# A change to a kernel

A Trainium2 kernel in raw Bass. Each change is traced through the code before it is run; then its result is given, and at the end why.

## The inputs

From the reference program:

~~~python
kernel_name = 'mk_conv_seq_d4_conv_nhwc384_r4_611aa4'
~~~

The reference program's inputs, by name, type and shape:

~~~text
x: float32 [4, 32, 32, 96]
L0_conv_sin: float32 [32, 32, 8]
L0_conv_cos: float32 [32, 32, 8]
L0_conv_mask: float32 [12, 1024, 1024]
L0_conv_pos_w: float32 [3, 3, 1, 96]
L0_conv_pos_b: float32 [96]
L0_conv_ln1_g: float32 [96]
L0_conv_ln1_b: float32 [96]
L0_conv_q_w: float32 [96, 96]
L0_conv_q_b: float32 [96]
L0_conv_k_w: float32 [96, 96]
L0_conv_k_b: float32 [96]
L0_conv_v_w: float32 [96, 96]
L0_conv_v_b: float32 [96]
L0_conv_lepe_w: float32 [5, 5, 1, 96]
L0_conv_lepe_b: float32 [96]
L0_conv_out_w: float32 [96, 96]
L0_conv_out_b: float32 [96]
L0_conv_ln2_g: float32 [96]
L0_conv_ln2_b: float32 [96]
L0_conv_fc1_w: float32 [96, 384]
L0_conv_fc1_b: float32 [384]
L0_conv_fc2_w: float32 [384, 96]
L0_conv_fc2_b: float32 [96]
L0_conv_dw_w: float32 [3, 3, 1, 384]
L0_conv_dw_b: float32 [384]
L1_conv_ln_g: float32 [96]
L1_conv_ln_b: float32 [96]
L1_conv_w_in: float32 [384, 96]
L1_conv_w_out: float32 [96, 192]
L1_conv_f_wih_fw: float32 [288, 192]
L1_conv_f_whh_fw: float32 [288, 96]
L1_conv_f_bih_fw: float32 [288]
L1_conv_f_bhh_fw: float32 [288]
L1_conv_f_wih_rv: float32 [288, 192]
L1_conv_f_whh_rv: float32 [288, 96]
L1_conv_f_bih_rv: float32 [288]
L1_conv_f_bhh_rv: float32 [288]
L1_conv_b_wih_fw: float32 [288, 192]
L1_conv_b_whh_fw: float32 [288, 96]
L1_conv_b_bih_fw: float32 [288]
L1_conv_b_bhh_fw: float32 [288]
L1_conv_b_wih_rv: float32 [288, 192]
L1_conv_b_whh_rv: float32 [288, 96]
L1_conv_b_bih_rv: float32 [288]
L1_conv_b_bhh_rv: float32 [288]
L2_conv_n1_g: float32 [96]
L2_conv_n1_b: float32 [96]
L2_conv_w_in: float32 [96, 192]
L2_conv_b_in: float32 [192]
L2_conv_k_conv: float32 [3, 3, 1, 192]
L2_conv_on_g: float32 [192]
L2_conv_on_b: float32 [192]
L2_conv_w_out: float32 [192, 96]
L2_conv_b_out: float32 [96]
L2_conv_n2_g: float32 [96]
L2_conv_n2_b: float32 [96]
L2_conv_w1: float32 [96, 384]
L2_conv_b1: float32 [384]
L2_conv_w2: float32 [384, 96]
L2_conv_b2: float32 [96]
L3_conv_n1_g: float32 [96]
L3_conv_n1_b: float32 [96]
L3_conv_w_in: float32 [96, 192]
L3_conv_b_in: float32 [192]
L3_conv_k_conv: float32 [3, 3, 1, 192]
L3_conv_on_g: float32 [192]
L3_conv_on_b: float32 [192]
L3_conv_w_out: float32 [192, 96]
L3_conv_b_out: float32 [96]
L3_conv_n2_g: float32 [96]
L3_conv_n2_b: float32 [96]
L3_conv_w1: float32 [96, 384]
L3_conv_b1: float32 [384]
L3_conv_w2: float32 [384, 96]
L3_conv_b2: float32 [96]
~~~

## The kernel

This version passes the check below. Parts that the changes do not touch are left out, as marked.

~~~python
import concourse.bass as bass
from concourse import mybir
from concourse.alu_op_type import AluOpType as ALU
from contextlib import ExitStack, contextmanager
F = mybir.dt.float32
BF = mybir.dt.bfloat16
H16 = mybir.dt.float16
ACT = mybir.ActivationFunctionType
AX = mybir.AxisListType
NB = 4
HH = 32
L = HH * HH
N = NB * L
C = 96
# ... lines 15 to 18 left out
BANK = 512
def cols(b):
    return slice(b * L, (b + 1) * L)
# ... lines 22 to 47 left out
def border(padded, width):
    _, _, rows, columns = padded.shape
    inner = slice(width, rows - width)
    return [padded[:, :, 0:width, :], padded[:, :, rows - width:rows, :],
            padded[:, :, inner, 0:width], padded[:, :, inner, columns - width:columns]]
def layernorm(nc, tag, src, dst, gain, bias, means, eps, beside=None, extra=None):
    average, collect, spread = means
    blocks = L // 128
    with ExitStack() as ctx:
# ... lines 57 to 61 left out
        parts = [sb(f"parts{i}", [128, 128], BF) for i in range(2)]
        mean = [ctx.enter_context(nc.psum_tensor(f"{tag}_mean{i}", [C, L], F)) for i in range(2)]
        factor = ctx.enter_context(nc.psum_tensor(f"{tag}_factor", [C, L], F))
        factor = [factor, mean[0], mean[1], factor]
        var = ctx.enter_context(nc.psum_tensor(f"{tag}_var", [128, BANK], F))
        mean_ok, centered, squared, var_ok, rooted, inverted, split, spread_ok, scaled = map(
# ... lines 68 to 75 left out
        def _(pe):
# ... lines 77 to 91 left out
            def spread_out(b):
# ... lines 93 to 97 left out
                for j in range(blocks):
                    mm = pe.matmul(factor[b][:, j * 128:(j + 1) * 128], spread[:, j, 0:C], parts[b % 2][:, :],
                                   start=(j % 4 == 0), stop=True, skip_group_check=True)
# ... lines 101 to 118 left out
        def _(ve):
# ... lines 120 to 122 left out
            def invert(b):
                inv, to = inverse[b % 2], parts[b % 2]
# ... lines 125 to 127 left out
                ve.tensor_scalar(to[:, :], inv[:, :], 1.0, None, ALU.mult).then_inc(split, 1)
                ve.wait_ge(split, 4 * b + 1)
                ve.tensor_tensor(inv[64:128, :], inv[64:128, :], to[64:128, :], ALU.subtract).then_inc(split, 1)
                ve.wait_ge(split, 4 * b + 2)
                ve.tensor_scalar(to[64:128, :], inv[64:128, :], 1.0, None, ALU.mult).then_inc(split, 1)
                ve.wait_ge(split, 4 * b + 3)
                ve.tensor_tensor(to[96:128, :], inv[96:128, :], to[96:128, :], ALU.subtract).then_inc(split, 1)
            def scale(b):
# ... lines 136 to 144 left out
            scale(0)
            invert(2)
            scale(1)
            invert(3)
            scale(2)
            if extra:
                extra.add_folded(ve)
            scale(3)
# ... lines 153 to 182 left out
def project(nc, tag, sources, weight, tiles, rows, finish, engine, beside=None):
    ring = 4
    with ExitStack() as ctx:
        product = [ctx.enter_context(nc.psum_tensor(f"{tag}_product{k}", [128, L], F)) for k in range(ring)]
# ... lines 187 to 211 left out
def depthwise(nc, tag, jobs, size, on_tensor, batch=tuple(range(NB)), ident=None, beside=None):
    work = [(k, b, half) for k in range(len(jobs)) for b in batch for half in range(2)]
    own, shared = work[:len(work) - on_tensor], work[len(work) - on_tensor:]
# ... lines 215 to 217 left out
    with ExitStack() as ctx:
        sem = lambda name: ctx.enter_context(semaphore(nc, f"{tag}_{name}"))
        tap_done, ident_ok, diag_ok, summed, taken = map(sem, ("tap_done", "ident", "diag", "summed", "taken"))
# ... lines 221 to 224 left out
        out_ps = [ctx.enter_context(nc.psum_tensor(f"{tag}_sum{i}", [P, BANK], F)) for i in range(8)]
        block = ctx.enter_context(nc.Block())
        HALF = HH // 2
        part = lambda t, b, rows: t[:, cols(b)].rearrange("p (y x) -> p y x", y=HH)[:, 0:rows]
# ... lines 229 to 238 left out
        def _(act):
            if not made:
                act.wait_ge(ident_ok, 2)
            for k in diag_jobs:
                for tap in range(T_):
                    act.activation(diag[k][:, tap, :], ident[:, :], ACT.Identity,
                                   scale=jobs[k][1][:, tap:tap + 1]).then_inc(diag_ok, 1)
# ... lines 246 to 269 left out
        def _(ve):
            done = 0
            for k in range(len(jobs)):
                padded, taps, bias, addend, out = jobs[k]
                images = [(b, HALF * sum((k, b, half) in own for half in range(2))) for b in batch]
                images = [(b, rows) for b, rows in images if rows]
                for tap in range(T_):
                    dy, dx = tap // size, tap % size
                    for b, rows in images:
                        window = padded[:, b, dy:dy + rows, dx:dx + HH]
                        dst = part(out, b, rows)
# ... lines 281 to 284 left out
                        elif tap == 0:
                            ve.scalar_tensor_tensor(dst, window, taps[:, 0:1], part(addend, b, rows), ALU.mult,
# ... lines 287 to 292 left out
                if bias is not None and addend is not None:
                    for b, rows in images:
                        ve.wait_ge(tap_done, done - len(images) + 1)
                        dst = part(out, b, rows)
# ... lines 297 to 300 left out
NG = 3
T = 16
NC = L // T
GC = 2 * NB
# ... lines 305 to 307 left out
def gate_tiles(nc, ctx):
    sb = lambda n, shape, dt=F: ctx.enter_context(nc.sbuf_tensor("g_" + n, shape, dt, side="right"))
    return dict(w_out=sb("w_out", [C, 2, C]), w_in=sb("w_in", [C, 4 * C]),
                wi=sb("wi", [C + 2, 2, 2, ND * NG, 128], H16), wp=sb("wp", [C + 1, 2, ND * NG, 128], H16),
                unscale=sb("unscale", [C, 2]), of_x=sb("of_x", [C + 2, 1], mybir.dt.int32))
def gate_loads(nc, ctx, d, gates):
    raw = lambda n, rows: ctx.enter_context(nc.sbuf_tensor("g_" + n, [rows, ND * NG, C], F))
    gates.update(wih=[raw(f"wih{k}", GATE_ROWS[k]) for k in range(2)], whh=raw("whh", C + 1),
                 loaded=ctx.enter_context(semaphore(nc, "g_loaded")))
    return [(gates["wih"][0][:, :, :], d["L1_wih"][0:C]), (gates["wih"][1][:, :, :], d["L1_wih"][C:2 * C + 2]),
            (gates["whh"][:, :, :], d["L1_whh"]), (gates["w_in"][:, :], d["L1_w_in"]),
            (gates["w_out"][:, :, :], d["L1_w_out"].rearrange("(s p) c -> p s c", p=C))]
GATE_LOADS = 5
def down_and_gates(nc, tag, x, h, w, gates):
# ... lines 322 to 324 left out
    wi, wp, unscale, of_x, wih, whh, w_in = (gates[n] for n in ("wi", "wp", "unscale", "of_x", "wih", "whh", "w_in"))
    recycle(nc)
    with ExitStack() as c:
        tmp = lambda n, s, dt=F: c.enter_context(nc.sbuf_tensor("g_" + n, s, dt))
        sem = lambda n: c.enter_context(semaphore(nc, f"g_{n}"))
        magnitude = [tmp(f"magnitude{k}", [C + 2, ND * NG, C]) for k in range(2)]
# ... lines 331 to 336 left out
        scale, negated = tmp("scale", [C + 2, 1], I32), tmp("negated", [C + 2, 1])
        of_wih, of_wih_negated = tmp("of_wih", [C + 2, 1]), tmp("of_wih_negated", [C + 2, 1])
        ring = 3
        product = [c.enter_context(nc.psum_tensor(f"{tag}_product{k}", [C, L], F)) for k in range(ring)]
        in_rows, small = (c.enter_context(nc.psum_tensor(f"g_{n}", s, F))
# ... lines 342 to 344 left out
        ident_ok, absolute, magnitude_read, reached, bounded, reduced, turned, picked, sent, high = map(
            sem, ("ident_ok", "absolute", "magnitude_read", "reached", "bounded", "reduced", "turned", "picked", "sent",
                  "high"))
        guarded, floored, widest, divided, scaled_by, whh_scaled, wih_scaled, part0 = map(
# ... lines 349 to 352 left out
        def _(po):
# ... lines 354 to 360 left out
            po.memset(wp[:, :, :, C:128], 0.0)
        @block.scalar
        def _(act):
            act.wait_ge(gates["loaded"], 16 * GATE_LOADS)
            act.activation(gain_size[:, :], gates["gain"][:, :], ACT.Abs).then_inc(absolute, 1)
            act.activation(offset_size[:, :], gates["offset"][:, :], ACT.Abs).then_inc(absolute, 1)
# ... lines 367 to 372 left out
            act.activation(wp[:, 0, :, 0:C], whole, ACT.Copy).then_inc(high, 1)
# ... lines 374 to 377 left out
        def _(pe):
            for b in range(NB):
                if b >= ring:
                    pe.wait_ge(taken, b - ring + 1)
                for k in range(2):
# ... lines 383 to 388 left out
                    if b == 0 and k == 0:
                        pe.wait_ge(reached, 1)
                        for m in range(2):
                            mm = pe.matmul(bound[:, m:m + 1], w_in_size[:, m * C:(m + 1) * C], reach[:, :],
                                           start=(m == 0), stop=True, skip_group_check=True)
# ... lines 394 to 404 left out
        def _(ve):
# ... lines 406 to 442 left out
            ve.tensor_scalar(scale[:, :], divisor[:, :].bitcast(I32), -1.0, (254 + 14) * E23, ALU.mult,
# ... lines 444 to 447 left out
            by = scale[:, :].bitcast(F)
# ... lines 449 to 452 left out
                                    ALU.mult).then_inc(scaled_by, 1)
            ve.wait_ge(scaled_by, 4)
            of_gate = lambda t: t.rearrange("p (d g) c -> p d g c", g=NG)
            keep_way, update = of_gate(whole), of_gate(whole)[:, :, 1, :]
            ve.tensor_scalar(keep_way[:, :, 0, :], keep_way[:, :, 0, :], by[0:C + 1], None, ALU.mult)
            ve.tensor_scalar(keep_way[:, :, 2, :], keep_way[:, :, 2, :], by[0:C + 1], None, ALU.mult)
            ve.tensor_scalar(update, update, negated[0:C + 1, :], None, ALU.mult).then_inc(whh_scaled, 1)
            for k in range(2):
                of = of_gate(wih[k][:, :, :])
                for g, factor in ((0, of_wih), (1, of_wih_negated), (2, of_wih)):
                    op = ve.tensor_scalar(of[:, :, g, :], of[:, :, g, :], factor[0:K[k], :], None, ALU.mult)
                op.then_inc(wih_scaled, 1)
            add(1)
            ve.wait_ge(high, 1)
            ve.tensor_tensor(wp[:, 1, :, 0:C], whole, wp[:, 0, :, 0:C], ALU.subtract)
            add(2)
            for k in range(2):
                ve.wait_ge(part0, k + 1)
                ve.tensor_tensor(wi[0:K[k], k, 1, :, 0:C], wih[k][:, :, :], wi[0:K[k], k, 0, :, 0:C], ALU.subtract)
            add(3)
def gru_phase(nc, inner, Y, wi, wp, unscale, ema):
    with ExitStack() as c:
        def sb(n, s, d=F): return c.enter_context(nc.sbuf_tensor("g_" + n, s, d))
        def sem(n): return c.enter_context(semaphore(nc, "g_" + n))
        hp = [sb(f"hp{u}", [97, GC, 2], H16) for u in range(2)]
        gates = [sb(f"gates{u}", [C, GC, 6]) for u in range(2)]
        e1 = [sb(f"e1{u}", [C, GC, 2]) for u in range(2)]
        hs = [sb(f"hs{u}", [C, 2, GC, 2]) for u in range(2)]
        zr_bank = {(u, k): c.enter_context(nc.psum_tensor(f"g_zr{u}{k}", [128, 2, 2, NB, 2 * T], F))
                   for u in range(2) for k in range(2)}
        n_bank = {(u, k): c.enter_context(nc.psum_tensor(f"g_n{u}{k}", [128, 4, 2 * NB, T], F))
                  for u in range(2) for k in range(2)}
        tn = {uk: t[0:C, 3].rearrange("p c t -> p (c t)")[:, 0:GC * 3].rearrange("p (c e) -> p c e", e=3)
# ... lines 486 to 493 stand in the diff
                   for uk, t in n_bank.items()}
        column = lambda u, t: t if u == 0 else T - 1 - t
        def projections(pe, chunk, items):
            k = chunk % 2
            for d, g, half, i in items:
                u, K, (px, pw) = d // 2, (96, 98)[half], PRODUCTS[i]
                at = T + chunk * T if u == 0 else L - chunk * T
                o = n_terms[u, k][:, (d % 2) * NB:(d % 2 + 1) * NB, 2, :] if g == 2 else \
                    zr_bank[u, k][:, 1 - g, d % 2, :, 0:T]
                x = inner[0:K, half, px, :, at:at + T]
                first = d % 2 == 0 and half == 0 and g != 1 and i == 0
                pe.matmul(o, wi[0:K, half, pw, d * NG + g, :], x, start=first, stop=False, skip_group_check=True)
        items = [(d, g, half, i) for d in range(ND) for g in range(NG) for half in range(2)
                 for i in range(len(PRODUCTS))]
        @block.tensor
        def _(pe):
            pe.wait_ge(init, 4)
            projections(pe, 0, items)
            for s in range(L):
                chunk, t = divmod(s, T)
                k = chunk % 2
                for u in range(2):
                    at = column(u, t)
                    for e, ok, parts in ((1, h1_ok, 2), (0, h2_ok, 1)):
                        pe.wait_ge(ok[u], s + 1)
                        for g in range(2):
                            for d in range(2):
                                for part in range(parts):
                                    mm = pe.matmul(zr_bank[u, k][:, 1 - g, d, :, at],
                                                   wp[0:97, part, (2 * u + d) * NG + g, :],
                                                   hp[u][0:97, d * NB:(d + 1) * NB, e], start=False,
                                                   stop=(e == 0), skip_group_check=True)
                    mm.then_inc(zr_mm[u], 1)
                    for d in range(2):
                        for part in range(2):
                            mm = pe.matmul(n_terms[u, k][:, d * NB:(d + 1) * NB, 0:2, at],
# ... lines 530 to 536 stand in the diff
                                    items[q * len(items) // (2 * T):(q + 1) * len(items) // (2 * T)])
        @block.vector
        def _(ve):
            for u in range(2):
                ve.memset(gates[u][:, :, :], 0.0).then_inc(init, 1)
                ve.wait_ge(init, 2 * u + 1)
                ve.memset(gates[u][:, :, 2:3], 1.0)
                ve.memset(hp[u][0:96, :, :], 0.0)
                ve.memset(hp[u][96:97, :, 1], 1.0)
                ve.memset(hp[u][96:97, :, 0], 0.0)
                ve.memset(hs[u][:, :, :, :], 0.0).then_inc(init, 1)
            ve.wait_ge(init, 4)
# ... lines 549 to 564 stand in the diff
                ve.wait_ge(n_and_zh[u], 2 * s + 2)
                keep = flat(gates[u][:, :, 0:6:3])
                ve.tensor_tensor_scan(flat(hp[u][0:C]), keep, flat(e1[u][:, :, :]), 0.0, ALU.mult,
                                      ALU.subtract).then_inc(h1_ok[u], 1)
                ve.tensor_tensor_scan(flat(hs[u][:, t % 2]), keep, flat(e1[u][:, :, :]), 0.0, ALU.mult,
                                      ALU.subtract).then_inc(h_ok[u], 1)
            def low_part(u, t, s):
                ve.wait_ge(h_ok[u], s + 1)
                ve.tensor_tensor(hp[u][0:C, :, 0], hs[u][:, t % 2, :, 1], hp[u][0:C, :, 1],
                                 ALU.subtract).then_inc(h2_ok[u], 1)
            for s in range(L):
                chunk, t = divmod(s, T)
                k = chunk % 2
                before_n(0, k, t, s)
                z_times_h(0, t, s)
                new_h(0, t, s)
                before_n(1, k, t, s)
                low_part(0, t, s)
                z_times_h(1, t, s)
                new_h(1, t, s)
                low_part(1, t, s)
        @block.scalar
        def _(act):
            to_gate, to_tanh = act.alloc_register("g_to_gate"), act.alloc_register("g_to_tanh")
            act.reg_load(to_gate, unscale[0:1, 0:1].bitcast(mybir.dt.int32))
            act.reg_load(to_tanh, unscale[0:1, 1:2].bitcast(mybir.dt.int32))
            act.preload_act_table(ACT.Sigmoid)
            for s in range(L):
                chunk, t = divmod(s, T)
                k = chunk % 2
# ... lines 595 to 602 stand in the diff
        @block.gpsimd
        def _(po):
            yv = Y[:, :, :].rearrange("p d (b t) -> p d b t", b=NB)
            for s in range(L):
                for u in range(2):
                    po.wait_ge(h_ok[u], s + 1)
                    if u:
                        po.sem_inc(seen, 1)
                    h = hs[u][:, s % 2, :, 1].rearrange("p (d b) -> p d b", d=2)
# ... lines 612 to 622 stand in the diff
LAG = 2
BESIDE = (0, 1, 2, 3)
OTHER_TAPS = [tap for tap in range(25) if tap != 12]
def attention(nc, mask, first_masks, first_mask_in, q_rows, k_rows, v_tokens, o_parts, first_parts, first_parts_in,
              vpad, lepe, lepe_w):
    with ExitStack() as ctx:
        sb = lambda name, shape, dt=F: ctx.enter_context(nc.sbuf_tensor("a_" + name, shape, dt))
        sem = lambda name: ctx.enter_context(semaphore(nc, "a_" + name))
        masks = [first_masks, [sb(f"mask1{c}", [128, L]) for c in range(4)]]
        qs = [sb(f"q{i}", [KR, BANK], BF) for i in range(2)]
        ks = [sb(f"k{i}", [KR, L], BF) for i in range(2)]
        vs = [sb(f"v{i}", [128, 8, 32]) for i in range(2)]
        negated = [sb(f"negated{i}", [128, L]) for i in range(4)]
        negmax = [sb(f"negmax{i}", [128, 1]) for i in range(4)]
        probs = [sb(f"probs{i}", [128, L]) for i in range(2)]
        probs_t = [sb(f"probs_t{i}", [128, 8, BANK]) for i in range(2)]
        o_sb = [sb(f"o_sb{i}", [128, BANK]) for i in range(2)]
        ident = sb("ident", [128, 128])
        term = sb("term", [C, HH, HH])
        convolved = sem("convolved")
        scores = [ctx.enter_context(nc.psum_tensor(f"a_scores{i}", [128, L], F)) for i in range(2)]
        turned = [ctx.enter_context(nc.psum_tensor(f"a_turned{i}", [128, 4, 128], F)) for i in range(3)]
        o_ps = ctx.enter_context(nc.psum_tensor("a_o", [128, BANK], F))
        def turned_bank(half, m):
            return turned[m % 2] if half == 0 else turned[2]
        qk_in = [sem(f"qk_in{i}") for i in range(2)]
# ... lines 649 to 665 left out
        def _(sp):
            def body(h, first, last):
                for half in range(2):
                    for b in range(NB):
                        p = b % 2
                        g = h * GROUPS_PER_HEAD + half * NB + b
                        if not (first and half == 0 and b < 2):
                            sp.wait_ge(scored, 4 * (g - 1))
                        one = slice(h, h + 1) if isinstance(h, int) else bass.ds(h, 1)
                        k = k_rows[b, one].rearrange("o c j t -> (o c j) t")
                        q = q_rows[b, one, :, :, half * BANK:(half + 1) * BANK].rearrange("o i c t -> (o i c) t")
                        sp.dma_start(ks[p][:, :], k.unsqueeze(0).broadcast_to([3, 3 * HD, L])
                                     ).then_inc(qk_in[p], 16)
                        sp.dma_start(qs[p][:, :], q.unsqueeze(1).broadcast_to([3 * HD, 3, BANK])
                                     ).then_inc(qk_in[p], 16)
                        if not (first and half == 0 and b < 3):
# ... lines 682 to 684 left out
                            gone = one if (b == 3 or half == 1) else (slice(h - 1, h) if isinstance(h, int)
# ... lines 686 to 705 left out
        def _(po):
# ... lines 707 to 725 left out
            def body(h, first, last):
                for half in range(2):
                    for b in range(NB):
                        g = h * GROUPS_PER_HEAD + half * NB + b
                        if not (first and half == 0 and b < 2):
# ... lines 731 to 733 left out
                        po.sem_inc(v_may, 1)
                        po.wait_ge(convolved, done(g))
                        po.tensor_copy(vs[b % 2][:, :, 0:8], head).then_inc(v_ok, 1)
                        if b == 1 and not (last and half == 1):
                            mask_load(h if half == 0 else h + 1, 1 - half, not (half == 0 and first))
# ... lines 739 to 754 left out
        def _(pe):
# ... lines 756 to 768 left out
            def values(g, p, part, guard):
                if part == 0:
# ... lines 771 to 773 left out
                if guard and part == 0:
                    pe.wait_ge(o_taken, g)
                for j in range(4):
                    kt = 4 * part + j
                    mm = pe.matmul(o_ps[32 * j:32 * j + 32, :], vs[p][:, kt, :], probs_t[p][:, kt, :],
                                   start=(part == 0), stop=(part == 1), tile_position=(0, 32 * j))
                if part == 1:
# ... lines 781 to 791 left out
            def body(h, first, last):
                for m, gi, c in chunk_steps():
                    n = h * CHUNKS_PER_HEAD + m
                    g = h * GROUPS_PER_HEAD + gi
                    if first and m == 0:
                        score(0, 0, 0, 0, 0, False)
                    if not (last and m == CHUNKS_PER_HEAD - 1):
                        ga = gi + (c == 3)
                        score(n + 1, (c + 1) % 4, ga % 2, h * GROUPS_PER_HEAD + ga, m + 1, not (first and m < 1))
                    if not (first and m == 0):
                        turn(n - 1, (m - 1) % CHUNKS_PER_HEAD, first and m < 3, first and m < 2)
                    if c == 2 and not (first and gi == 0):
                        values(g - 1, (gi - 1) % 2, 0, not (first and gi < 2))
                    if c == 0 and not (first and gi < 2):
# ... lines 806 to 812 left out
        def copy_turned(eng, half, n, m, g, gi, first):
            eng.wait_ge(turned_ok[half], n + 1)
            if m % 4 == 0 and not (first and gi < 2):
# ... lines 816 to 823 left out
        def _(ve):
            def body(h, first, last):
                for m, gi, c in chunk_steps():
# ... lines 827 to 832 left out
                    if not (first and m < 4):
                        ve.wait_ge(expd, n - 3)
                    ve.sem_inc(max_may, 1)
                    ve.tensor_tensor_reduce(out=negated[m % 4][:, :], in0=scores[m % 2][:, :],
                                            in1=masks[half][c][:, :], scale=-1.0, scalar=3.0e38, op0=ALU.add,
                                            op1=ALU.min, accum_out=negmax[m % 4][:, :]).then_inc(maxed, 1)
                    if not (first and m < LAG):
                        copy_turned(ve, 0, n - LAG, (m - LAG) % CHUNKS_PER_HEAD,
                                    h * GROUPS_PER_HEAD + (m - LAG) // 4, ((m - LAG) // 4) % GROUPS_PER_HEAD, first)
# ... lines 842 to 846 left out
        def _(act):
# ... lines 848 to 852 left out
            def body(h, first, last):
                for m, gi, c in chunk_steps():
# ... lines 855 to 857 left out
                    if not (first and m < 2):
                        act.wait_ge(turned_ok[1], n - 1)
                    act.activation(probs[m % 2][:, :], negated[m % 4][:, :], ACT.Exp, bias=negmax[m % 4][:, :],
                                   scale=-1.0).then_inc(expd, 1)
                    if not (first and m == 0):
                        copy_turned(act, 1, n - 1, (m - 1) % 32, h * GROUPS_PER_HEAD + (m - 1) // 4,
                                    ((m - 1) // 4) % GROUPS_PER_HEAD, first)
                    if c == 1 and not (first and gi < 2):
                        take_o(g - 2, (gi - 2) % GROUPS_PER_HEAD, not (first and gi < 4))
# ... lines 867 to 871 left out
def bass_program(nc, d):
    RETIRED.clear()
    q_rows = nc.dram_tensor("q_rows", [NB, NH, 3, HD, L], BF, kind="Internal").ap()
    k_rows = nc.dram_tensor("k_rows", [NB, NH, HD, 3, L], BF, kind="Internal").ap()
    o_parts = nc.dram_tensor("o_parts", [NH, 2, NB, 4, 9, BANK], F, kind="Internal").ap()
    with ExitStack() as ctx:
        x = ctx.enter_context(nc.sbuf_tensor("x", [C, N], F))
        eps5 = ctx.enter_context(nc.sbuf_tensor("eps5", [128, 1], F))
        eps6 = ctx.enter_context(nc.sbuf_tensor("eps6", [128, 1], F))
# ... lines 881 to 883 left out
        chosen = ctx.enter_context(nc.sbuf_tensor("chosen", [128, 8], F))
        def constants(po, ready, chosen_ok):
# ... lines 886 to 893 left out
            for n, part in enumerate(PARTS):
                po.wait_ge(ready, 2 + n)
                op = po.affine_select(out=chosen[:, :], in_=chosen[:, :], compare_op=ALU.not_equal, fill=1.0,
                                      base=-part, pattern=[[-1, 8]], channel_multiplier=1)
# ... lines 898 to 900 left out
        with ExitStack() as gates_ctx:
            gates = retention_block(nc, d, x, v, vector_pairs, means, eps6, constants, chosen, q_rows, k_rows, o_parts,
# ... lines 903 to 910 left out
            gru_block(nc, x, v, means, eps5, gates, preparation)
# ... lines 912 to 918 left out
def packed_vectors(nc, ctx, d):
    out, pairs = {}, []
    for table, names, rows in (("channel_vectors", CHANNEL_VECTORS, C), ("hidden_vectors", HIDDEN_VECTORS, 128)):
        t = ctx.enter_context(nc.sbuf_tensor(table, [rows, sum(tiles for _, tiles in names)], F))
        at = 0
        for name, tiles in names:
            out[name] = t[:, at:at + tiles]
            at += tiles
# ... lines 927 to 936 left out
def feed_forward(nc, d, x, xn, h, w, gates):
    tag = "m0"
    recycle(nc)
    with ExitStack() as ctx:
        sb = lambda name, shape, dt=F: ctx.enter_context(nc.sbuf_tensor(f"{tag}_{name}", shape, dt))
        loads = gate_loads(nc, ctx, d, gates)
        with ExitStack() as c2:
            pad = [c2.enter_context(nc.sbuf_tensor(f"{tag}_pad{f}", [128, NB, HH + 2, HH + 2], F)) for f in range(FT)]
            def borders_and_loads(block):
                @block.sync
                def _(sp):
                    for dst, src in loads:
                        sp.dma_start(dst, src).then_inc(gates["loaded"], 16)
# ... lines 950 to 965 left out
        down_and_gates(nc, tag + "_down", x, h, w, gates)
def rows_and_values(nc, v, xn, weights, vw, tables, rows, vt, vpad, lepe, lepe_w):
    jobs = [(b, side) for b in range(NB) for side in "qk"]
    with ExitStack() as c:
# ... lines 970 to 972 left out
        parts = [sb(f"parts{i}", [C, 3, L], BF) for i in range(ring)]
        turned = [sb(f"turned{i}", [C, 2, L]) for i in range(4)]
        product = [c.enter_context(nc.psum_tensor(f"r_product{i}", [C, L], F)) for i in range(3)]
        tokens = [c.enter_context(nc.psum_tensor(f"r_tokens{i}", [128, 4, 128], F)) for i in range(2)]
        rows_ready, values_ready, tokens_ready = sem("rows_ready"), sem("values_ready"), sem("tokens_ready")
        rotated, values_taken, tokens_taken = sem("rotated"), sem("values_taken"), sem("tokens_taken")
        summed, part0, rest0, part1, part2 = map(sem, ("summed", "part0", "rest0", "part1", "part2"))
# ... lines 980 to 982 left out
        piece = lambda n, p: parts[n % ring][:, p, :]
# ... lines 984 to 1032 left out
        def _(act):
# ... lines 1034 to 1036 left out
            def centre(b):
                act.wait_ge(values_taken, b + 1)
                act.activation(lepe[:, cols(b)].rearrange("c (y x) -> c y x", y=HH), vpad[:, b, 2:2 + HH, 2:2 + HH],
                               ACT.Identity, bias=v["L0_lepe_b"][:, :], scale=lepe_w[:, 12:13])
# ... lines 1041 to 1066 left out
        def _(sp):
            for n, (b, side) in enumerate(jobs):
                sp.wait_ge(part2, n + 1)
                if side == "k":
                    sp.dma_start(rows["k"][b].rearrange("h c j t -> (h c) j t"),
                                 parts[n % ring][:, :, :]).then_inc(sent[n % ring], 16)
                else:
                    for i in range(3):
                        sp.dma_start(rows["q"][b, :, i], parts[n % ring][:, i, :]).then_inc(sent[n % ring], 16)
            for i in range(ring):
                sp.wait_ge(sent[i], sent_by(len(jobs) + i))
def retention_block(nc, d, x, v, vector_pairs, mean96, eps6, constants, chosen, q_rows, k_rows, o_parts, gates_ctx):
    with ExitStack() as outer:
# ... lines 1080 to 1091 left out
        with ExitStack() as ctx:
# ... lines 1093 to 1100 left out
            rest += [(vw[0:C, :], d["L0_v_w"]), (vw[C:C + 1, :], d["L0_v_b"].rearrange("(o c) -> o c", o=1)),
                     (lepe_w[:, :], d["L0_lepe_w"])] + [
                         (trig[n][:, :], d["L0_" + n].unsqueeze(0).broadcast_to([NH, HD, L])) for n in trig]
# ... lines 1104 to 1109 left out
            with nc.sbuf_tensor("r_xpad", [C, NB, HH + 2, HH + 2], F) as xpad,                     nc.sbuf_tensor("r_pos_ident", [C, C], F) as pos_ident:
                with ExitStack() as c:
# ... lines 1112 to 1137 left out
                    def _(act):
# ... lines 1139 to 1148 left out
                        act.activation(mean96[2][:, :, :], chosen[:, :].unsqueeze(2).broadcast_to([128, 8, 128]), ACT.Copy)
# ... lines 1150 to 1169 left out
        gates = gate_tiles(nc, gates_ctx)
        gates.update(gain=v["L1_ln_g"], offset=v["L1_ln_b"])
        recycle(nc)
        with ExitStack() as ctx:
            sb = lambda name, shape, dt=F: ctx.enter_context(nc.sbuf_tensor("o_" + name, shape, dt))
            sem = lambda name: ctx.enter_context(semaphore(nc, "o_" + name))
            later_parts = {b: sb(f"part{b}", [C, 4, 2, BANK]) for b in range(1, NB)}
            part = [first_parts] + [[later_parts[b][:, j] for j in range(4)] for b in range(1, NB)]
# ... lines 1178 to 1180 left out
            inverse = [ctx.enter_context(nc.psum_tensor(f"o_inverse{i}", [C, 2, BANK], F)) for i in range(2)]
            product = [ctx.enter_context(nc.psum_tensor(f"o_product{i}", [C, 2, BANK], F)) for i in range(2)]
            loaded = [first_parts_in] + [sem(f"loaded{b}") for b in range(1, NB)]
            norm_in, head_ok, later_ok, halved, summed, pairs_ok, inv_ok, spread_ok, normed, ready, taken = map(
# ... lines 1185 to 1187 left out
            def loads_of(eng, half):
# ... lines 1189 to 1191 left out
                for b in range(1, NB):
                    for j in range(4):
                        eng.dma_start(part[b][j][:, half, :], o_parts[:, half, b, j, 0:8, :]).then_inc(loaded[b], 16)
# ... lines 1195 to 1201 left out
            def _(po):
# ... lines 1203 to 1209 left out
                for b in range(NB):
                    po.wait_ge(loaded[b], 16 * 8)
                    po.tensor_tensor(part[b][2], part[b][2], part[b][3], ALU.add).then_inc(later_ok, 1)
# ... lines 1213 to 1248 left out
            def _(ve):
                def first_half(b):
                    p = part[b]
                    ve.wait_ge(loaded[b], 16 * 8)
                    ve.tensor_tensor(p[0], p[0], p[1], ALU.add).then_inc(halved, 1)
                def sum_of(b):
                    p, o = part[b], total[b % 2][:, :, :]
# ... lines 1256 to 1283 left out
        with ExitStack() as ctx:
# ... lines 1285 to 1288 left out
            feed_forward(nc, d, x, xn, hidden, mlp_w, gates)
    return gates
def project_and_split(nc, xn, w_in, of_x, y, z, inner, ema):
    with ExitStack() as ctx:
        sem = lambda name: ctx.enter_context(semaphore(nc, "s_" + name))
        product = [ctx.enter_context(nc.psum_tensor(f"s_in_product{m}", [C, L], F)) for m in range(4)]
        ready, part0, split, gated, ones_ok = map(sem, ("in_ready", "part0", "split", "gated", "ones_ok"))
        by = of_x[0:C, 0:1].bitcast(F)
        block = ctx.enter_context(nc.Block())
        parts = lambda h, b: [inner[0:C, h, p, b, T:T + L] for p in range(2)]
# ... lines 1299 to 1309 left out
        def _(act):
            for b in range(NB):
                for h in range(2):
                    act.wait_ge(ready, 4 * b + h + 1)
                    act.activation(parts(h, b)[0], product[h][:, :], ACT.Identity, scale=by).then_inc(part0, 1)
# ... lines 1315 to 1333 left out
def gru_block(nc, x, v, mean96, eps5, gates, ema):
    with ExitStack() as outer:
        z = outer.enter_context(nc.sbuf_tensor("s_z", [C, 2, N], F))
        y = outer.enter_context(nc.sbuf_tensor("s_y", [C, 2, N], F))
        with ExitStack() as mid:
# ... lines 1339 to 1343 left out
            inner = mid.enter_context(nc.sbuf_tensor("s_inner", [C + 2, 2, 2, NB, L + 2 * T], H16))
# ... lines 1345 to 1391 left out
    w.update(raw=raw, w_in=sb("w_in_g", [C, 2 * C]), w_out=sb("w_out_g", [C, 2, C + 1]), w1=sb("w1_g", [C, FFN]),
             w2=sb("w2", [128, FT, C + 1]), taps=sb("taps", [C, 2, TAPS]), in_bias=sb("in_bias", [C, 2]),
             plain=sb("plain", [C, 2]), bias=sb("bias", [C + 1, 2]), up_bias=sb("up_bias", [128, FT]))
# ... lines 1395 to 1400 left out
class EmaPreparation:
# ... lines 1402 to 1412 left out
    def begin(self, c, c_norm):
        nc = self.nc
        tmp = lambda name, shape, dt=F: c.enter_context(nc.sbuf_tensor("e_" + name, shape, dt))
# ... lines 1416 to 1418 left out
        both = c_norm.enter_context(nc.psum_tensor("e_folded", [128, BANK], F))
# ... lines 1420 to 1438 left out
        po.affine_select(out=ident[:, :], in_=ident[:, :], compare_op=ALU.not_equal, fill=1.0, base=0,
                         pattern=[[-1, 128]], channel_multiplier=1).then_inc(set_up, 1)
        po.affine_select(out=centre[:, 0:C], in_=centre[:, 0:C], compare_op=ALU.not_equal, fill=1.0 - 1.0 / C,
                         base=0, pattern=[[-1, C]], channel_multiplier=1).then_inc(set_up, 1)
        po.affine_select(out=uncentre[0:C, :], in_=uncentre[0:C, :], compare_op=ALU.not_equal, fill=1.0, base=0,
                         pattern=[[-1, C]], channel_multiplier=1).then_inc(set_up, 1)
        po.wait_ge(set_up, 3)
        po.memset(uncentre[C:C + 1, :], 1.0)
        po.affine_select(out=self.collect[2 * C][:, :, :, :], in_=self.collect[2 * C][:, :, :, :],
                         compare_op=ALU.not_equal, fill=0.5 / C, base=0, pattern=[[1, TURNS], [0, 4], [-1, 32]],
                         channel_multiplier=0)
    def fold(self, pe):
        pe.wait_ge(self.loaded, 16 * len(self.loads_))
        for i, w in enumerate(self.layers):
            raw, to = w["raw"], self.folded[:, i, :]
# ... lines 1454 to 1456 left out
            for m in range(2):
                pe.matmul(to[0:C, m:m + 1], raw["w_in"][:, m * C:(m + 1) * C], w["n1_b"], start=False, stop=True,
                          skip_group_check=True)
# ... lines 1460 to 1463 left out
    def centre_biases(self, pe):
        pe.wait_ge(self.set_up, 2)
        pe.wait_ge(self.plain_ok, 4)
        for i, w in enumerate(self.layers):
            mm = pe.matmul(self.centred[:, i, :], self.centre[:, :], w["plain"][:, :], start=(i == 0), stop=True,
                           skip_group_check=True)
# ... lines 1470 to 1518 left out
def ema_layers(nc, layers, x, out, matrices):
# ... lines 1520 to 1522 left out
    own = lambda i: slice((i % NB) * L, (i % NB + 1) * L)
    part = lambda i, h: slice((i % NB) * L + h * BANK, (i % NB) * L + (h + 1) * BANK)
    bank = lambda h: slice(h * BANK, (h + 1) * BANK)
    R = C + 1
    with ExitStack() as c:
# ... lines 1528 to 1541 left out
        ring = [c.enter_context(nc.psum_tensor(f"e_ring{i}", [128, BANK], F)) for i in range(2)]
        f_centred, f_var, f_spread, in_ready = map(sem, ("f_centred", "f_var", "f_spread", "in_ready"))
        m_var, m_spread, up_ready, down_ready = map(sem, ("m_var", "m_spread", "up_ready", "down_ready"))
# ... lines 1545 to 1553 left out
        f_split, m_split, e_split = map(sem, ("f_split", "m_split", "e_split"))
# ... lines 1555 to 1566 left out
        def _(sp):
            for i in range(NB, ITEMS):
                sp.wait_ge(unloaded, 2 * (i - NB + 1))
                sp.dma_start(out[:, own(i)], x[:, own(i)]).then_inc(stored, 16)
            sp.wait_ge(stored, 16 * NB)
        @block.tensor
        def _(pe):
# ... lines 1574 to 1585 left out
            def turn_pairs(e, pairs):
                for p in pairs:
                    if p >= 2:
                        pe.wait_ge(turn_taken, TURNS * e + p - 1)
                    for s in range(2):
                        j = (2 * p + s) % TURNS
                        for m in range(2):
                            t = local[e % 2][:, m, :]
                            tile = t[:, j * 128:(j + 1) * 128] if p < TURNS // 2 else t[:, j:L:TURNS]
                            at = (2 * s + m) * C
                            mm = pe.transpose(turn[p % 2][:, at:at + C], tile, ident[0:C, 0:C])
                    mm.then_inc(turned, 1)
            def mix_tile(m):
# ... lines 1599 to 1602 left out
                for j in range(TURNS):
                    for h in range(2):
                        mm = pe.matmul(mix[m][0:C, h * BANK + j:(h + 1) * BANK:TURNS], tokens[:, TURNS + j, w],
                                       along_columns[:, h * 64:(h + 1) * 64], start=False, stop=(j == TURNS - 1),
                                       skip_group_check=True)
# ... lines 1608 to 1723 left out
        def _(act):
# ... lines 1725 to 1752 left out
            for k in slots:
                f, v, e, m, g = stages(k)
                if f is not None:
                    if f < NB:
                        act.wait_ge(f_centred, 2 * (f + 1))
                        act.activation(f_squares[:, :], mix[0][0:C, :], ACT.Square).then_inc(f_squared, 1)
                        act.activation(res[:, own(f)], mix[0][0:R, :], ACT.Copy).then_inc(f_copied, 1)
                    else:
                        act.wait_ge(m_added, 2 * (f - NB + 1))
                        act.activation(f_squares[:, :], res[0:C, own(f)], ACT.Square).then_inc(f_squared, 1)
                if e is not None:
                    take_turns(e, range(0, 2))
                if g is not None:
                    for h in range(2):
                        act.wait_ge(whole, 2 * (g - NB) + h + 1)
                        act.activation(x[:, part(g, h)], ring[h][0:C, :], ACT.Copy).then_inc(unloaded, 1)
                if m is not None:
                    act.wait_ge(e_added, 2 * (m + 1))
                    act.activation(m_squares[:, :], res[0:C, own(m)], ACT.Square).then_inc(m_squared, 1)
# ... lines 1772 to 1797 left out
        def _(ve):
# ... lines 1799 to 1809 left out
            def invert(inv, dev, parts, rooted, i, inverted, done):
# ... lines 1811 to 1813 left out
                ve.tensor_scalar(parts[:, :], inv[:, :], 1.0, None, ALU.mult).then_inc(done, 1)
                ve.wait_ge(done, 4 * i + 1)
                ve.tensor_tensor(inv[64:128, :], inv[64:128, :], parts[64:128, :], ALU.subtract).then_inc(done, 1)
                ve.wait_ge(done, 4 * i + 2)
                ve.tensor_scalar(parts[64:128, :], inv[64:128, :], 1.0, None, ALU.mult).then_inc(done, 1)
                ve.wait_ge(done, 4 * i + 3)
                ve.tensor_tensor(parts[96:128, :], inv[96:128, :], parts[96:128, :], ALU.subtract).then_inc(done, 1)
# ... lines 1821 to 1826 left out
            def add_back(ready, i, column, added):
                for h in range(2):
                    ve.wait_ge(ready, 2 * i + h + 1)
                    ve.scalar_tensor_tensor(res[:, part(i, h)], ring[h][0:R, :], weights(i)["bias"][:, column:column + 1],
                                            res[:, part(i, h)], ALU.add, ALU.add).then_inc(added, 1)
# ... lines 1832 to 1930 left out
~~~

## The check

Each version is built for the chip and then run in the instruction-level simulator with its race detector on. The run must end, and the outputs must be finite and agree with the reference within bounds. A version can fail by a data race, a semaphore race, a deadlock, NaN or inf, wrong values, a read of memory that it has not written, or a refusal by the build. The simulator fills memory that was never written with NaN and refuses most reads of bytes that still belong to an earlier tile. The race detector takes semaphore waits and drains, with what follows from them, as order. Queue order serves between TensorE's matmuls and transposes, except in the row-tile case below; on another engine it does not order a compute instruction's write after an earlier compute instruction's read, whatever the distance. It also counts as data races, when nothing orders them, two engines on one PSUM bank and 32-partition quadrant, reads included; two matmuls from different row tiles of one tiling mode into one bank and quadrant; and two Pool instructions in which different Q7 cores both read or both write the same 16 partitions, the cores being counted from each operand's start partition. A wait on an engine's compute instruction covers its earlier compute instructions. Most reads of SBUF or PSUM bytes last written under another tensor's name are refused, padding included.

## Change 1, to the kernel above

~~~diff
--- before.py
+++ after.py
@@ -486,8 +486,8 @@
               for uk, t in n_bank.items()}
         init, seen = sem("init"), sem("seen")
         pair = lambda n: [sem(f"{n}{u}") for u in range(2)]
-        h1_ok, h2_ok, zr_mm, n_and_gates, pre, n_and_zh, h_ok, y_ok = map(
-            pair, ("h1", "h2", "zr_mm", "n_and_gates", "pre", "n_and_zh", "h", "y"))
+        h1_ok, h2_ok, zr_mm, n_and_reset, pre, n_and_zh, h_ok, y_and_update = map(
+            pair, ("h1", "h2", "zr_mm", "n_and_reset", "pre", "n_and_zh", "h", "y_and_update"))
         block = c.enter_context(nc.Block())
         flat = lambda t: t.rearrange("p c e -> p (c e)")
         n_terms = {uk: t[:, 0:3].rearrange("p a c t -> p (a c) t").rearrange("p (c e) t -> p c e t", e=3)
@@ -530,7 +530,7 @@
                                            wp[0:97, part, (2 * u + d) * NG + 2, :],
                                            hp[u][0:97, d * NB:(d + 1) * NB, :],
                                            start=False, stop=(part == 1), skip_group_check=True)
-                    mm.then_inc(n_and_gates[u], 1)
+                    mm.then_inc(n_and_reset[u], 1)
                     q = 2 * t + u
                     if chunk + 1 < NC:
                         projections(pe, chunk + 1,
@@ -549,16 +549,16 @@
             for u in range(2):
                 ve.sem_inc(h1_ok[u], 1)
                 ve.sem_inc(h2_ok[u], 1)
-                ve.sem_inc(y_ok[u], 1)
+                ve.sem_inc(y_and_update[u], 1)
             ema.scale_weights(ve)
             ema.scan_matrices(ve)
             def before_n(u, k, t, s):
-                ve.wait_ge(n_and_gates[u], 2 * s + 2)
+                ve.wait_ge(n_and_reset[u], 2 * s + 2)
                 ve.tensor_tensor_scan(flat(tn[u, k]), flat(gates[u][:, :, 0:6:2]),
                                       flat(n_terms[u, k][0:C, :, :, column(u, t)]),
                                       0.0, ALU.mult, ALU.add).then_inc(pre[u], 1)
             def z_times_h(u, t, s):
-                ve.wait_ge(y_ok[u], s + 1)
+                ve.wait_ge(y_and_update[u], 2 * s + 2)
                 ve.scalar_tensor_tensor(e1[u][:, :, 1], gates[u][:, :, 3], -1.0, hs[u][:, 1 - t % 2, :, 1],
                                         ALU.add, ALU.mult).then_inc(n_and_zh[u], 1)
             def new_h(u, t, s):
@@ -595,8 +595,10 @@
                 for u in range(2):
                     zr = zr_bank[u, k][0:C, :, :, :, column(u, t)].rearrange("p g d b -> p g (d b)")
                     act.wait_ge(zr_mm[u], s + 1)
-                    act.activation(gates[u][:, :, 3:5].rearrange("p c g -> p g c"), zr, ACT.Sigmoid,
-                                   scale=to_gate).then_inc(n_and_gates[u], 1)
+                    act.activation(gates[u][:, :, 4], zr[:, 1, :], ACT.Sigmoid,
+                                   scale=to_gate).then_inc(n_and_reset[u], 1)
+                    act.activation(gates[u][:, :, 3], zr[:, 0, :], ACT.Sigmoid,
+                                   scale=to_gate).then_inc(y_and_update[u], 1)
                     act.wait_ge(pre[u], s + 1)
                     act.activation(e1[u][:, :, 0], tn[u, k][:, :, 2], ACT.Tanh,
                                    scale=to_tanh).then_inc(n_and_zh[u], 1)
@@ -612,11 +614,11 @@
                     token = s if u == 0 else L - 1 - s
                     to = yv[:, :, :, token:token + 1]
                     if s < L // 2:
-                        po.tensor_copy(to, h.unsqueeze(3)).then_inc(y_ok[u], 1)
+                        po.tensor_copy(to, h.unsqueeze(3)).then_inc(y_and_update[u], 1)
                     else:
                         if s == L // 2:
-                            po.wait_ge(y_ok[1 - u], L // 2 + 1)
-                        po.tensor_tensor(to, to, h.unsqueeze(3), ALU.add).then_inc(y_ok[u], 1)
+                            po.wait_ge(y_and_update[1 - u], L + 2)
+                        po.tensor_tensor(to, to, h.unsqueeze(3), ALU.add).then_inc(y_and_update[u], 1)
 KR = 9 * HD
 GROUPS_PER_HEAD = 2 * NB
 CHUNKS_PER_HEAD = 4 * GROUPS_PER_HEAD
~~~

### Trace

1. Hunks in order, L = 1024, T = 16.
   - Names: `n_and_gates` becomes `n_and_reset`, `y_ok` becomes `y_and_update`, one semaphore per u.
   - TensorE: the last n matmul increments `n_and_reset[u]`.
   - VectorE: the starting increment goes to `y_and_update[u]`; `before_n` waits `n_and_reset[u]` at 2s+2; `z_times_h` waits `y_and_update[u]` at 2s+2, formerly s+1.
   - ScalarE: one sigmoid over `gates[u][:, :, 3:5]` becomes two, first column 4 from `zr[:, 1, :]` (increments `n_and_reset`), then column 3 from `zr[:, 0, :]` (increments `y_and_update`).
   - Pool: increments renamed; the wait at s = L/2 goes from L//2+1 to L+2 on `y_and_update[1 - u]`.

2. Operands of the split sigmoid. `zr` is [96, 2, 8] after `rearrange("p g d b -> p g (d b)")`; `zr[:, 1, :]` is [96, 8]. The output `gates[u][:, :, 4]` is [96, 8] of fp32 with step 6. The d step is NB·2T and the b step 2T, so (d b) is a uniform step of 32 floats. ScalarE may read PSUM and write SBUF, and `scale=to_gate` is the register used before. Which half is which? TensorE writes g to `zr_bank[u, k][:, 1 - g, d, :, at]`, so slot 1 holds g = 0 and slot 0 holds g = 1. The old form put slot 0 in column 3 and slot 1 in column 4. The new lines keep that map exactly.

3. Who reads each column? `before_n` reads `gates[u][:, :, 0:6:2]`, columns 0, 2 and 4, so it needs only the first sigmoid. `z_times_h` reads column 3. `new_h` reads `gates[u][:, :, 0:6:3]`, columns 0 and 3. So the early wait needs column 4 only, and the later wait must cover column 3.

4. Count on `n_and_reset[u]`. At step s TensorE has given at most s+1 and ScalarE s+1, so 2s+2 requires both. Neither can run ahead: step s+1 on TensorE waits `h1_ok[u]` at s+2, which comes from `new_h(u, s)`, after `before_n(u, s)`. The wait has only one set that meets it.

5. Count on `y_and_update[u]` at `z_times_h`.
   - s = 0: VectorE start 1, ScalarE 1, Pool 0; the wait is 2, met.
   - s = 1: 1 + ScalarE 2 + Pool 1 = 4; the wait is 4.
   - s = 512: 1 + 513 + 512 = 1026; the wait is 1026.
   - s = 1023: 1 + 1024 + 1023 = 2048; the wait is 2048.

   Could another increment stand in for Pool's missing one? Pool's step s waits `h_ok[u]` at s+1, given by the second scan of `new_h(u, s)`, later on VectorE than this wait. ScalarE's step s+1 waits `zr_mm[u]` at s+2, which follows `h1_ok[u]` at s+2, also given by `new_h(u, s)`. So at the wait the largest possible value is 2s+2 and every one of those increments is needed. The different engines cannot substitute for one another.

6. Does the wait still order the reuse of buffers? `z_times_h` overwrites `e1[u][:, :, 1]`, read by the scans of step s-1. Pool's increment for s-1 followed `po.wait_ge(h_ok[u], s)`, which covers both scans. The scan into `hs[u][:, t % 2]` needs Pool's read of step s-2, and that is included. `new_h` reads column 3 after `z_times_h` on the same queue, whose wait already covered the update sigmoid.

7. Write after read on column 3: the update sigmoid of s+1 against the scans of step s. ScalarE waits `zr_mm[u]` at s+2; TensorE first waited `h2_ok[u]` at s+2, from `low_part(u, s)`, which waits `h_ok[u]` at s+1, the second scan. Column 4 is read earlier, by `before_n(u, s)`, and the same chain covers it.

8. PSUM: the second sigmoid still reads `zr_bank[u, k]` after `n_and_reset` has been signalled. Can VectorE or TensorE meet it there? `before_n` touches `n_bank[u, k]`, another tensor; each zr tensor is 2·2·4·32 = 512 floats, a whole bank. TensorE, having incremented `zr_mm[u]`, goes to `n_terms[u, k]`, then to projections into the chunk+1 banks (other k), then to the other u. It returns to `zr_bank[u, k]` only after `h1_ok[u]`, which follows `new_h`, which follows `z_times_h` and so the update sigmoid.

9. The chunk turn: at s = 16, u = 0, q = 0, projections of chunk 2 write the k = 0 banks. The items start with d = 0, so u = 0; `zr_bank[0, 0]` was last read by ScalarE's update sigmoid at s = 15. TensorE has waited `h1_ok[0]` at 17, from `new_h(0, 15)`, after that read. Items with d ≥ 2 (u = 1) start at half the list, q = 16, t = 8, when TensorE has already waited u = 1's `h1_ok` at least through s = 23. No overlap. The start flag clearing a bank comes under the same order.

10. Pool's wait at s = 512, u = 0: `y_and_update[1]` at 1026. By then Pool has given 512 to u = 1, VectorE 1, so 513 must come from ScalarE: its step 512 update for u = 1. Does that depend on Pool's waiting step? Pool has just passed `h_ok[0]` at 513. ScalarE finishes u = 0's tanh, then waits `zr_mm[1]` at 513; TensorE needs `h1_ok[1]` and `h2_ok[1]` at 513, from `new_h(1, 511)` and `low_part(1, 511)`. `z_times_h(1, 511)` needs 1024 = 1 + 512 + 511, Pool through s = 510 only. The sigmoid therefore comes without Pool's step 512. No cycle.

11. Does 1026 prove Pool's own s = 511 write? Without it the most is 1 + 511 + 513 = 1025, since ScalarE's step 513 lies behind `z_times_h(1, 512)`, which itself needs 1026. So it does. ScalarE's step 513 may raise the value to 1027 while Pool waits: does that open another way to meet the wait? No; that increment follows all the first 1026.

12. The wait for u = 1 at s = 512: `y_and_update[0]` at 1026. Pool has issued its step 512 for u = 0, behind `h_ok[0]` at 513, so ScalarE has given at least 513: 1 + 513 + 513 = 1027 once that step has landed, 1 + 513 + 512 = 1026 before. It passes at once, and the first 1026 include Pool's s = 511 write. Token for u = 1 is 1023 - 512 = 511, written by u = 0 at s = 511. Later adds read tokens written at earlier s, covered too.

13. Names and neighbours: no old name remains in the printed lines of `gru_phase`. ScalarE's two neighbouring sigmoids write disjoint columns and only read zr. The memset of `gates` is behind `pe.wait_ge(init, 4)` and the matmul chain to `zr_mm`.

14. Weighing: no fault was found. The riskiest access is the VectorE read of column 3, closed by `ve.wait_ge(y_and_update[u], 2 * s + 2)`, whose count admits only one set of increments. Next comes Pool's L + 2, closed by the sum 1 + 512 + 513 and by ScalarE's independence of Pool's step 512. The forecast is a pass, with the remaining doubt on how strictly the detector treats three engines incrementing one semaphore.

Verdict before the run: it passes the check (chance of passing: 90 in 100).

### Result

The version passed the check. It also gave the right result on a Trainium2 chip.

## Why change 1 passed

A near version failed with a data race:

~~~text
PsumBankConflict: PSUM bank conflict (core 0): DVE READ(g_n00) and the earlier Activation READ(g_n00) both use PSUM bank 4, partitions 0-31, and nothing orders them: the earlier instruction is Activation instruction #1037 and engine DVE is only synchronized with Activation instructions through #1036.
Prior Instruction I-66585 : ACT Activation wait:S[g_n_and_reset0]>=2 out=[dt.float32@g_gates0_set+3:[[48, 96], [6, 8]]] in=[dt.float32@g_n00_set+384:[[512, 96], [16, 8]], 0, R[Activation_g_to_gate], 0] func=ActivationFunctionType.Sigmoid  update:S[g_y_and_update0]++1
[cut]
~~~

From that version to this one (the hunks that bear on the fault; 3 others are left out):

~~~diff
--- before.py
+++ after.py
@@ -479,16 +479,14 @@
         e1 = [sb(f"e1{u}", [C, GC, 2]) for u in range(2)]
         hs = [sb(f"hs{u}", [C, 2, GC, 2]) for u in range(2)]
-        r_bank = {(u, k): c.enter_context(nc.psum_tensor(f"g_r{u}{k}", [128, 4, 2 * NB, T], F))
-                  for u in range(2) for k in range(2)}
+        zr_bank = {(u, k): c.enter_context(nc.psum_tensor(f"g_zr{u}{k}", [128, 2, 2, NB, 2 * T], F))
+                   for u in range(2) for k in range(2)}
         n_bank = {(u, k): c.enter_context(nc.psum_tensor(f"g_n{u}{k}", [128, 4, 2 * NB, T], F))
                   for u in range(2) for k in range(2)}
-        tn = {uk: t[0:C, 1].rearrange("p c t -> p (c t)")[:, 0:GC * 3].rearrange("p (c e) -> p c e", e=3)
-              for uk, t in r_bank.items()}
-        reset = {(u, k): r_bank[u, k][:, 0] for u in range(2) for k in range(2)}
-        update = {(u, k): n_bank[u, k][:, 3] for u in range(2) for k in range(2)}
+        tn = {uk: t[0:C, 3].rearrange("p c t -> p (c t)")[:, 0:GC * 3].rearrange("p (c e) -> p c e", e=3)
+              for uk, t in n_bank.items()}
         init, seen = sem("init"), sem("seen")
         pair = lambda n: [sem(f"{n}{u}") for u in range(2)]
-        h1_ok, h2_ok, r_mm, n_and_reset, pre, n_and_zh, h_ok, y_and_update = map(
-            pair, ("h1", "h2", "r_mm", "n_and_reset", "pre", "n_and_zh", "h", "y_and_update"))
+        h1_ok, h2_ok, zr_mm, n_and_reset, pre, n_and_zh, h_ok, y_and_update = map(
+            pair, ("h1", "h2", "zr_mm", "n_and_reset", "pre", "n_and_zh", "h", "y_and_update"))
         block = c.enter_context(nc.Block())
         flat = lambda t: t.rearrange("p c e -> p (c e)")
@@ -599,10 +594,9 @@
                 k = chunk % 2
                 for u in range(2):
-                    at = column(u, t)
-                    act.wait_ge(r_mm[u], s + 1)
-                    act.activation(gates[u][:, :, 4], reset[u, k][0:C, :, at], ACT.Sigmoid,
+                    zr = zr_bank[u, k][0:C, :, :, :, column(u, t)].rearrange("p g d b -> p g (d b)")
+                    act.wait_ge(zr_mm[u], s + 1)
+                    act.activation(gates[u][:, :, 4], zr[:, 1, :], ACT.Sigmoid,
                                    scale=to_gate).then_inc(n_and_reset[u], 1)
-                    act.wait_ge(n_and_reset[u], 2 * s + 2)
-                    act.activation(gates[u][:, :, 3], update[u, k][0:C, :, at], ACT.Sigmoid,
+                    act.activation(gates[u][:, :, 3], zr[:, 0, :], ACT.Sigmoid,
                                    scale=to_gate).then_inc(y_and_update[u], 1)
                     act.wait_ge(pre[u], s + 1)
~~~

The split lets VectorE start after the reset sigmoid alone: `ve.wait_ge(n_and_reset[u], 2 * s + 2)` in `before_n` needs the final n matmul and column 4, but not the update sigmoid that follows on ScalarE. That sigmoid may therefore still read PSUM while `before_n` reads `n_terms[u, k]` and writes `tn[u, k]`.

What keeps this safe is where the update sums live. `zr_bank[u, k]` is 2·2·4·32 = 512 floats, a full bank, and `before_n` touches only `n_bank[u, k]`. Column 3 is covered later by `ve.wait_ge(y_and_update[u], 2 * s + 2)`.

The near version put the update sums in `n_bank[u, k][:, 3]`, offset 3·128 = 384, which is the message's `g_n00_set+384`. Its sigmoid waited `n_and_reset[u]` at 2s + 2, the same value that released `before_n`, so two reads of bank 4 ran unordered: DVE was synchronized through #1036, the update sigmoid was #1037.

The deciding rule is the check's one against two engines on one bank and quadrant, reads included; the Trainium skill's page on PSUM measures ScalarE-read with VectorE-read colliding on trn2. In the passing kernel ScalarE's one read of the n bank, the tanh, waits `pre[u]`, and `new_h` waits `n_and_zh[u]`.

The trace in hindsight. The forecast was right. Step 8 decided it: it asked whether the later sigmoid could meet VectorE in PSUM and closed that with "another tensor" and the 512-float bank, the very point where the near version failed. Steps 5 and 10 to 12 recount correctly: 2, 4, 1026 and 2048 at the `z_times_h` wait, 1025 without Pool's step 511, and 1027 for u = 1.

Step 9 relies on `ND`, whose definition is left out; the `d // 2` index and `(2 * u + d) * NG` support four. The pass settles step 14's doubt about three engines incrementing one semaphore, for this simulator; the right result on the chip is reported separately.

To carry over. To carry over, when one activation is split so that another engine may start after its first half, check that the second half's PSUM operand is not in a bank and quadrant that engine then reads or writes with nothing to order the two, and that a later wait counts the second half before its output is used.
